# A change to a kernel

A Trainium2 kernel in raw Bass. Each change is traced through the code before it is run; then its result is given, and at the end why.

## The inputs

From the reference program:

~~~python
kernel_name = 'mk_cond_seq_d1_seqx_r4_31f89e'
~~~

The reference program's inputs, by name, type and shape:

~~~text
x: float32 [8, 512, 256]
cond_2048: float32 [8, 512]
mask_BxSx1_fk1: float32 [8, 512, 1]
L0_cond_ln_w: float32 [256]
L0_cond_ln_b: float32 [256]
L0_cond_Wq: float32 [256, 256]
L0_cond_bq: float32 [256]
L0_cond_Wk: float32 [256, 256]
L0_cond_bk: float32 [256]
L0_cond_Wv: float32 [256, 256]
L0_cond_bv: float32 [256]
L0_cond_W_emb: float32 [512, 512]
L0_cond_b_emb: float32 [512]
L0_cond_ln2_w: float32 [256]
L0_cond_ln2_b: float32 [256]
L0_cond_W_out: float32 [256, 256]
L0_cond_b_out: float32 [256]
~~~

## The kernel

This version passes the check below. Parts that the changes do not touch are left out, as marked.

~~~python
from contextlib import ExitStack
import concourse.bass as bass
from concourse import mybir
ALU = mybir.AluOpType
ACT = mybir.ActivationFunctionType
AX = mybir.AxisListType
F32 = mybir.dt.float32
F32R = mybir.dt.float32r
I32 = mybir.dt.int32
P = 128
HEADS = 8
EPS = 1e-5
# ... lines 13 to 15 left out
NEWTON = 3
NEWTON_OPS = 4
def block(nc, x, cond, mask, ln_w, ln_b, Wq, bq, Wk, bk, Wv, bv, W_emb, b_emb, ln2_w, ln2_b, W_out, b_out, out):
    B, S, D = x.shape
    TE = cond.shape[1]
    T = S // P
    C = D // P
    DH = D // HEADS
    HC = P // DH
# ... lines 25 to 30 left out
    with ExitStack() as ctx:
        def sb(name, shape, dt=F32):
            return ctx.enter_context(nc.sbuf_tensor(name, shape, dt))
        def sem(name):
            return ctx.enter_context(nc.semaphore(name))
        bank = [ctx.enter_context(nc.psum_tensor(f"bank{n}", [P, 512], F32)) for n in range(8)]
        K_BANKS = [0, 1]
        QV_BANKS = [2, 3, 4, 5]
        KT_BANKS = [0, 1]
        YT_BANKS = [6, 7]
        QT_BANKS = [2, 3]
        ATT_BANK = 0
# ... lines 43 to 48 stand in the diff
        head_block = sb("head_block", [P, HC, DH])
        ones = sb("ones", [P, P], F32R)
        wk_raw = sb("wk_raw", [P, C, D])
        wk_hi, wk_lo = sb("wk_hi", [P, C, D], F32R), sb("wk_lo", [P, C, D], F32R)
        wqv_raw = sb("wqv_raw", [P, C, 2 * D])
        wqv_hi, wqv_lo = sb("wqv_hi", [P, C, 2 * D], F32R), sb("wqv_lo", [P, C, 2 * D], F32R)
        wo_raw = sb("wo_raw", [P, C, D])
        wo_hi, wo_lo = sb("wo_hi", [P, C, D], F32R), sb("wo_lo", [P, C, D], F32R)
# ... lines 57 to 76 left out
        mod_scale, mod_shift = sb("mod_scale", [P, C, B]), sb("mod_shift", [P, C, B])
        mask_col = sb("mask_col", [P, B, T])
        x_all = sb("x_all", [P, B, T, D])
# ... lines 80 to 82 left out
        stats2, mv2, var2, rstd2, newt2 = (sb("stats2", [P, T, 6]), sb("mv2", [P, T, 2]), sb("var2", [P, T]),
                                           sb("rstd2", [P, T]), sb("newt2", [P, T]))
# ... lines 85 to 90 left out
        k_sb, v_sb = sb("k_sb", [P, T, D]), sb("v_sb", [P, T, D])
        q_max = sb("q_max", [P, T, HEADS])
        q_exp = sb("q_exp", [P, T, D])
        qT = sb("qT", [P, C, S])
        att = sb("att", [P, C, P + HC])
        q_rsum = sb("q_rsum", [P, T, HEADS])
        y_sb = sb("y_sb", [P, T, D])
        mean_rstd, y_bias = sb("mean_rstd", [P, T]), sb("y_bias", [P, T])
        h_full, h_tanh = sb("h_full", [P, C, S]), sb("h_tanh", [P, C, S])
        h_hi, h_lo = sb("h_hi", [P, C, S], F32R), sb("h_lo", [P, C, S], F32R)
        x_in, half_x_in, mask_in, stored = sem("x_in"), sem("half_x_in"), sem("mask_in"), sem("stored")
        cond_in, wk_in, wqv_in, wo_in, rows_in, bias_rows_in, emb_in, maskcol_in, bo_in = (
            sem("cond_in"), sem("wk_in"), sem("wqv_in"), sem("wo_in"), sem("rows_in"), sem("bias_rows_in"), sem("emb_in"),
            sem("maskcol_in"), sem("bo_in"))
        ident_zero, ident_ready, consts_ready = sem("ident_zero"), sem("ident_ready"), sem("consts_ready")
        cols_mm, cols_ready = sem("cols_mm"), sem("cols_ready")
        w_hi_ready, w_lo_ready, newton_step = sem("w_hi_ready"), sem("w_lo_ready"), sem("newton_step")
        bias_col_mm, bias_row_mm, bias_step, bias_ready = (
            sem("bias_col_mm"), sem("bias_row_mm"), sem("bias_step"), sem("bias_ready"))
        cond_tanh_ready, cond_silu_ready, cond_T_mm, cond_T_ready, emb_mm, emb_step, mod_ready = (
            sem("cond_tanh_ready"), sem("cond_silu_ready"), sem("cond_T_mm"), sem("cond_T_ready"), sem("emb_mm"),
            sem("emb_step"), sem("mod_ready"))
        xT_mm, k_mm, qv_mm, kT_mm, qT_mm, att_mm, y_mm, yT_mm, o_mm = (
            sem("xT_mm"), sem("k_mm"), sem("qv_mm"), sem("kT_mm"), sem("qT_mm"), sem("att_mm"), sem("y_mm"),
            sem("yT_mm"), sem("o_mm"))
        ln1_step, seed1, xhat_ready, xT_lo_ready = sem("ln1_step"), sem("seed1"), sem("xhat_ready"), sem("xT_lo_ready")
        k_masked, k_step, k_bias_ready = sem("k_masked"), sem("k_step"), sem("k_bias_ready")
        q_max_ready, q_shifted = sem("q_max_ready"), sem("q_shifted")
# ... lines 119 to 124 stand in the diff
        mask_ready, newton1_step, rstd1_ready, newton2_step, rstd2_ready, yhat_ready, h_lo_ready, x_biased = (
            sem("mask_ready"), sem("newton1_step"), sem("rstd1_ready"), sem("newton2_step"), sem("rstd2_ready"),
            sem("yhat_ready"), sem("h_lo_ready"), sem("x_biased"))
        mean_rstd_ready, y_bias_ready = sem("mean_rstd_ready"), sem("y_bias_ready")
        passed = sem("passed")
        program = ctx.enter_context(nc.Block())
# ... lines 131 to 134 left out
        def _(sp):
# ... lines 136 to 138 left out
            def load_mask(n):
                sp.dma_start(mask_raw[:], mask_rows[bass.ds(n, 1)].broadcast_to([P, S])).then_inc(mask_in, 16)
            def store(n):
                sp.wait_ge(out_ready, n * C + C)
                sp.dma_start(out_rows[bass.ds(n, 1)].rearrange("a p n -> (a p) n"),
                             x_all[:, bass.ds(n, 1)].rearrange("p a t d -> p (a t d)")).then_inc(stored, 16)
            half = T // 2
            for b, arrived in enumerate((half_x_in, x_in)):
                sp.dma_start(x_all[:, 0, b * half:(b + 1) * half, :].rearrange("p t d -> p (t d)"),
                             x_rows[0][:, b * half * D:(b + 1) * half * D]).then_inc(arrived, 16)
# ... lines 149 to 153 left out
            sp.dma_start(wqv_raw[:, :, 0:D], Wq.rearrange("(c p) n -> p c n", p=P)).then_inc(wqv_in, 16)
            sp.dma_start(wqv_raw[:, :, D:2 * D], Wv.rearrange("(c p) n -> p c n", p=P)).then_inc(wqv_in, 16)
            sp.dma_start(bqv_in[:, 0:D], bq.rearrange("(a d) -> a d", a=1)).then_inc(bias_rows_in, 16)
            sp.dma_start(bqv_in[:, D:2 * D], bv.rearrange("(a d) -> a d", a=1)).then_inc(bias_rows_in, 16)
            load_mask(0)
            sp.dma_start(mask_col[:], mask.rearrange("b (p t) o -> p b (t o)", t=T)).then_inc(maskcol_in, 16)
            sp.dma_start(bo_all[:], b_out.rearrange("(a d) -> a d", a=1).broadcast_to([P, D])).then_inc(bo_in, 16)
# ... lines 161 to 176 left out
            for b in range(2):
                sp.wait_ge(out_ready, C * (B - 1) + b + 1)
                tiles = slice(b * T // 2, (b + 1) * T // 2)
                sp.dma_start(out_rows[B - 1][:, tiles.start * D:tiles.stop * D],
                             x_all[:, B - 1, tiles].rearrange("p t d -> p (t d)")).then_inc(stored, 16)
            sp.wait_ge(stored, 16 * (B + 1))
        @program.tensor
        def _(pe):
            def split_product(out_ap, stationary, moving, last=None, before=None):
                for c in range(C):
                    if before is not None:
                        before(c)
                    s_hi, s_lo = stationary(c)
                    m_hi, m_lo = moving(c)
                    nc.tensor.matmul(out_ap, lhsT=s_hi, rhs=m_hi, start=c == 0, stop=False)
                    nc.tensor.matmul(out_ap, lhsT=s_hi, rhs=m_lo, start=False, stop=False)
                    ins = nc.tensor.matmul(out_ap, lhsT=s_lo, rhs=m_hi, start=False, stop=c == C - 1 and last is None)
                if last is not None:
                    if before is not None:
                        before(C)
                    ins = nc.tensor.matmul(out_ap, lhsT=last[0], rhs=last[1], start=False, stop=True)
                return ins
            def tokens(t):
                return slice(t * P, (t + 1) * P)
            def channels(c):
                return slice(c * P, (c + 1) * P)
# ... lines 203 to 221 left out
            def next_project_k(n):
                pe.wait_ge(xT_lo_ready, n * C + C)
                project_k(n, 0)
                pe.wait_ge(y_ready, n * T - T + 1)
                project_k(n, 1)
            def project_qv(n, t, first):
# ... lines 228 to 230 left out
                if not first and t < 2:
                    pe.wait_ge(y_ready, n * T - T + t + 2)
                split_product(bank[QV_BANKS[t]][:, :],
                              lambda c: (xT_hi[:, c, tokens(t)], xT_lo[:, c, tokens(t)]),
                              lambda c: (wqv_hi[:, c, :], wqv_lo[:, c, :]),
                              last=(ones[:], bqv_parts[:]), before=await_bias if first else None).then_inc(qv_mm, 1)
            def transpose_k(n, out):
                if out:
                    pe.wait_ge(out_ready, n * C - C)
# ... lines 240 to 246 left out
            def transpose_y(n, first=False):
                if first:
                    pe.wait_ge(emb_step, 1)
                pe.wait_ge(yhat_ready, n * T + T)
                for c in range(C):
                    for t in range(T):
                        ins = nc.tensor.transpose(bank[YT_BANKS[c]][:, tokens(t)], y_sb[:, t, channels(c)], ident[:])
                    ins.then_inc(yT_mm, 1)
            def transpose_q(n):
                pe.wait_ge(q_exp_ready, n * T + T)
                pe.wait_ge(v_ready, n * T + 2)
                for c in range(C):
                    for t in range(T):
                        ins = nc.tensor.transpose(bank[QT_BANKS[c]][:, tokens(t)], q_exp[:, t, channels(c)], ident[:])
                    ins.then_inc(qT_mm, 1)
            def attend_k_v(n):
                pe.wait_ge(k_low_ready, n + 1)
                pe.wait_ge(k_high_ready, n + 1)
                pe.wait_ge(v_ready, n * T + T)
                for c in range(C):
                    for t in range(T):
                        ins = nc.tensor.matmul(bank[ATT_BANK][:, channels(c)], lhsT=k_sb[:, t, channels(c)],
                                               rhs=v_sb[:, t, channels(c)], start=t == 0, stop=t == T - 1)
# ... lines 270 to 295 stand in the diff
                    for c in range(C):
                        ins = nc.tensor.matmul(bank[BIAS_COL_BANK][:, m:m + 1], lhsT=wk_raw[:, c, channels(m)],
                                               rhs=ln_b_col[:, c:c + 1], start=c == 0, stop=c == C - 1)
                ins.then_inc(bias_col_mm, 1)
            def bias_row():
# ... lines 301 to 318 left out
            def step(i, number=2, last=False):
                first, second = number == 0, number == 1
                project_qv(i, 0, first)
                project_qv(i, 1, first)
                if second:
                    embed()
                if number >= 2:
                    project_out(i - 2)
                project_qv(i, 2, first)
                project_qv(i, 3, first)
                transpose_k(i, number >= 2)
                if not first:
                    transpose_y(i - 1, second)
                transpose_q(i)
                attend_k_v(i)
                if not last:
                    transpose_x(i + 1)
                attend_q(i, first)
                if not last:
                    next_project_k(i + 1)
            pe.wait_ge(ident_ready, 1)
            pe.wait_ge(rows_in, 16 * len(vectors))
            nc.tensor.transpose(bank[COLS_BANK][:, 0:VR], vec_rows[:], ident[0:VR, 0:VR]).then_inc(cols_mm, 1)
# ... lines 342 to 348 left out
            pe.wait_ge(cond_T_ready, 1)
            first_project_k(1)
            pe.wait_ge(w_lo_ready, 2)
            step(0, number=0)
            step(1, number=1)
# ... lines 354 to 362 stand in the diff
                await_then(dve, step_sem, n * 4 + 1)
                for t in range(T):
                    ins = nc.vector.bn_aggr(mv[:, t, :], stats[:, t, :])
                ins.then_inc(step_sem, 1)
            def add_eps(n, mv, var, step_sem):
                dve.wait_ge(step_sem, n * 4 + 2)
                nc.vector.tensor_scalar(var[:], mv[:, :, 1], EPS, None, ALU.add).then_inc(step_sem, 1)
# ... lines 370 to 372 left out
            def guess(n, bits, rstd, step_sem, seed_sem):
                dve.wait_ge(step_sem, n * 4 + 4)
                nc.vector.tensor_scalar(rstd[:].bitcast(I32), bits[:], -1.0, float(RSQRT_MAGIC), ALU.mult,
                                        ALU.add).then_inc(seed_sem, 1)
            def newton_stages(count, var, rstd, work, ready):
                def square():
                    nc.vector.tensor_tensor(work[:], rstd[:], rstd[:], ALU.mult).then_inc(newton_step, 1)
                def half_product():
                    nc.vector.scalar_tensor_tensor(out=work[:], in0=work[:], scalar=-0.5, in1=var[:], op0=ALU.mult,
                                                   op1=ALU.mult).then_inc(newton_step, 1)
                def correct():
                    return nc.vector.scalar_tensor_tensor(out=rstd[:], in0=work[:], scalar=1.5, in1=rstd[:], op0=ALU.add,
                                                          op1=ALU.mult)
                def stage(s, at):
                    if at or s:
                        dve.wait_ge(newton_step, count + 3 * s + at)
                    (square, half_product)[at]()
                def corrected(s):
                    dve.wait_ge(newton_step, count + 3 * s + 2)
                    correct().then_inc(newton_step if s < NEWTON - 1 else ready, 1)
                return [stage_of for s in range(NEWTON) for stage_of in
                        (lambda s=s: stage(s, 0), lambda s=s: stage(s, 1), lambda s=s: corrected(s))]
# ... lines 395 to 407 left out
            def y_stages(n):
                return [lambda: average(n, stats2, mv2, ln2_step), lambda: add_eps(n, mv2, var2, ln2_step),
                        lambda: halve_bits(n, var2, bits2, ln2_step), lambda: guess(n, bits2, rstd2, ln2_step, seed2)]
            def normalise_x(n):
                dve.wait_ge(rstd1_ready, n + 1)
                for t in range(T):
                    nc.vector.tensor_scalar(xhat[:, t, :], x_all[:, bass.ds(n, 1), t, :].rearrange("p a d -> p (a d)"),
                                            mv1[:, t, 0:1], rstd1[:, t:t + 1], ALU.subtract, ALU.mult).then_inc(xhat_ready, 1)
            def rest_of_xT(n):
                for c in range(C):
                    dve.wait_ge(xT_hi_ready, n * C + c + 1)
                    nc.vector.tensor_tensor(xT_lo[:, c, :], bank[XT_BANKS[c]][:, :], xT_hi[:, c, :].bitcast(F32),
                                            ALU.subtract).then_inc(xT_lo_ready, 1)
            def mask_k(n, c):
                dve.wait_ge(mask_ready, n + 1)
                await_then(dve, k_mm, n * C + c + 1)
                nc.vector.tensor_tensor_reduce(k_exp[:, c, :], bank[K_BANKS[c]][:, :],
                                               mask_add[:].rearrange("p t s -> p (t s)"), 1.0, LOWEST,
                                               ALU.add, ALU.max, k_max[:, c:c + 1]).then_inc(k_masked, 1)
            def shift_k(n):
                dve.wait_ge(k_masked, n * C + C)
                nc.vector.tensor_tensor(k_shift[:], k_max[:], bk_col[:], ALU.add).then_inc(k_step, 1)
            def bias_k(n):
                dve.wait_ge(k_step, n + 1)
                nc.vector.tensor_tensor(k_bias[:], bk_col[:], k_shift[:], ALU.subtract).then_inc(k_bias_ready, 1)
            def shift_q(n, t):
                q = bank[QV_BANKS[t]][:, 0:D].rearrange("p (h d) -> p h d", h=HEADS)
                dve.wait_ge(qv_mm, n * T + t + 1)
                nc.vector.tensor_reduce(q_max[:, t, :], q, AX.X, ALU.max).then_inc(q_max_ready, 1)
                dve.wait_ge(q_max_ready, n * T + t + 1)
                nc.vector.tensor_tensor(q_exp[:, t, :].rearrange("p (h d) -> p h d", h=HEADS), q,
                                        q_max[:, t, :].unsqueeze(2).to_broadcast([P, HEADS, DH]),
                                        ALU.subtract).then_inc(q_shifted, 1)
            def copy_k(n):
                dve.wait_ge(kT_mm, n * 2 + 1)
                nc.vector.tensor_copy(k_sb[:, 0:2, :].rearrange("p t d -> p (t d)"), bank[KT_BANKS[0]][:, :]).then_inc(k_low_ready, 1)
            def invert_k_sum(n):
                dve.wait_ge(k_exp_ready, n * C + C)
                nc.vector.reciprocal(k_rsum[:], k_sum[:]).then_inc(rsum_ready, 1)
            def normalise_att(n):
                dve.wait_ge(rsum_ready, n + 1)
                dve.wait_ge(att_mm, n + 1)
                for c in range(C):
# ... lines 451 to 471 stand in the diff
                                               op0=ALU.add, op1=ALU.mult).then_inc(h_ready, 1)
            def add_out(n, b):
                dve.wait_ge(x_biased, n + 1)
                dve.wait_ge(o_mm, n * 2 + b + 1)
                rows = x_all[:, bass.ds(n, 1), 2 * b:2 * b + 2, :].rearrange("p a t d -> p (a t d)")
                nc.vector.tensor_tensor(rows, bank[O_BANKS[b]][:, :], rows, ALU.add).then_inc(out_ready, 1)
# ... lines 478 to 483 left out
            def rest_of_wo():
                dve.wait_ge(w_hi_ready, 3)
                nc.vector.tensor_tensor(wo_lo[:], wo_raw[:], wo_hi[:].bitcast(F32), ALU.subtract).then_inc(w_lo_ready, 1)
            def copy_cols():
                dve.wait_ge(cols_mm, 1)
                nc.vector.tensor_copy(vec_cols[:], bank[COLS_BANK][:, 0:VR]).then_inc(cols_ready, 1)
            def key_bias():
                dve.wait_ge(bias_col_mm, 1)
                nc.vector.tensor_tensor(bk_col[:], bank[BIAS_COL_BANK][:, 0:C], bk_in[:], ALU.add).then_inc(bias_ready, 1)
            def query_value_bias():
# ... lines 494 to 496 left out
                nc.vector.tensor_tensor(bqv_row[:], bank[BIAS_ROW_BANK][0:1, :], bqv_in[:], ALU.add).then_inc(bias_step, 1)
# ... lines 498 to 500 left out
                nc.vector.tensor_tensor(bqv_parts[32:33, :], bqv_row[:], bqv_parts[0:1, :].bitcast(F32),
                                        ALU.subtract).then_inc(bias_ready, 1)
            def silu_cond():
                dve.wait_ge(cond_tanh_ready, 1)
                nc.vector.scalar_tensor_tensor(out=cond_silu2[:], in0=cond_tanh[:], scalar=1.0, in1=cond_sb[:],
                                               op0=ALU.add, op1=ALU.mult).then_inc(cond_silu_ready, 1)
            def copy_cond_T():
                dve.wait_ge(cond_T_mm, 1)
                nc.vector.tensor_copy(cond_T[:].rearrange("p k b -> p (k b)"), bank[COND_T_BANK][:, 0:KE * B]).then_inc(cond_T_ready, 1)
            def modulation():
# ... lines 511 to 515 left out
                dve.wait_ge(emb_step, 1)
                nc.vector.tensor_scalar(half_gain[:], emb_T[:, 0:C, :], 1.0, 0.5, ALU.add, ALU.mult)
                nc.vector.tensor_scalar(half_shift[:], emb_T[:, C:2 * C, :], 0.5, None, ALU.mult).then_inc(emb_step, 1)
                dve.wait_ge(emb_step, 2)
                for c in range(C):
                    nc.vector.tensor_scalar(mod_scale[:, c, :], half_gain[:, c, :], ln2_w_col[:, c:c + 1], None, ALU.mult)
# ... lines 522 to 534 stand in the diff
                if second:
                    modulation()
                shift_q(i, 2)
                shift_q(i, 3)
                copy_k(i)
                invert_k_sum(i)
                if stats:
                    x_statistics(i + 2)
                    x_stage[0]()
                if not first:
                    gate_h(i - 1, 0)
                if stats:
                    x_stage[1]()
# ... lines 548 to 573 stand in the diff
            silu_cond()
            dve.wait_ge(seed1, 1)
            newton_x = newton_stages(0, var1, rstd1, newt1, rstd1_ready)
            for stage in newton_x[:3]:
                stage()
            copy_cols()
            for stage in newton_x[3:]:
# ... lines 581 to 592 left out
            mask_k(0, 1)
            shift_k(0)
            bias_k(0)
            step(0, number=0)
            rest_of_wo()
            step(1, number=1)
# ... lines 599 to 611 stand in the diff
                for c in range(C):
                    act.wait_ge(xT_mm, n * C + c + 1)
                    nc.scalar.activation(xT_hi[:, c, :], bank[XT_BANKS[c]][:, :], ACT.Copy).then_inc(xT_hi_ready, 1)
            def exp_k(n):
                act.wait_ge(k_bias_ready, n + 1)
                for c in range(C):
                    nc.scalar.activation(k_exp[:, c, :], k_exp[:, c, :], ACT.Exp, bias=k_bias[:, c:c + 1],
                                         accum_out=k_sum[:, c:c + 1]).then_inc(k_exp_ready, 1)
            def exp_q_and_mask_v(n, t):
                act.wait_ge(q_shifted, n * T + t + 1)
                nc.scalar.activation(q_exp[:, t, :], q_exp[:, t, :], ACT.Exp).then_inc(q_exp_ready, 1)
                nc.scalar.activation(v_sb[:, t, :], bank[QV_BANKS[t]][:, D:2 * D], ACT.Copy,
                                     scale=mask_col[:, bass.ds(n, 1), t:t + 1].rearrange("p a t -> p (a t)")).then_inc(v_ready, 1)
            def normalise_y(n):
                act.wait_ge(y_bias_ready, n + 1)
                for t in range(T):
                    nc.scalar.activation(y_sb[:, t, :], y_sb[:, t, :], ACT.Identity, scale=rstd2[:, t:t + 1],
                                         bias=y_bias[:, t:t + 1]).then_inc(yhat_ready, 1)
            def copy_k(n):
                act.wait_ge(kT_mm, n * 2 + 2)
                nc.scalar.activation(k_sb[:, 2:4, :].rearrange("p t d -> p (t d)"), bank[KT_BANKS[1]][:, :],
                                     ACT.Copy).then_inc(k_high_ready, 1)
            def copy_qT(n):
                for c in range(C):
                    act.wait_ge(qT_mm, n * C + c + 1)
                    nc.scalar.activation(qT[:, c, :], bank[QT_BANKS[c]][:, :], ACT.Copy).then_inc(qT_ready, 1)
            def modulate(n, c):
                scale = mod_scale[:, c, bass.ds(n, 1)]
                shift = mod_shift[:, c, bass.ds(n, 1)]
                act.wait_ge(yT_mm, n * C + c + 1)
                nc.scalar.activation(h_full[:, c, :], bank[YT_BANKS[c]][:, :], ACT.Identity, scale=scale, bias=shift)
                nc.scalar.activation(h_tanh[:, c, :], bank[YT_BANKS[c]][:, :], ACT.Tanh, scale=scale, bias=shift).then_inc(tanh_ready, 1)
            def split_hi_h(n):
# ... lines 645 to 651 stand in the diff
                    normalise_y(i - 1)
                exp_q_and_mask_v(i, 2)
                exp_q_and_mask_v(i, 3)
                copy_k(i)
                if second:
                    act.wait_ge(mod_ready, 1)
# ... lines 658 to 670 stand in the diff
            act.wait_ge(cols_ready, 1)
            for arrived, raw, hi in ((16, wk_raw, wk_hi), (32, wqv_raw, wqv_hi)):
                act.wait_ge(wk_in if raw is wk_raw else wqv_in, arrived)
                for c in range(C):
                    ins = nc.scalar.activation(hi[:, c, :], raw[:, c, :], ACT.Copy, scale=ln_w_col[:, c:c + 1])
                ins.then_inc(w_hi_ready, 1)
            split_hi_x(0)
            act.wait_ge(wo_in, 16)
            nc.scalar.activation(wo_hi[:], wo_raw[:], ACT.Copy).then_inc(w_hi_ready, 1)
            act.wait_ge(maskcol_in, 16)
            exp_k(0)
            step(0, first=True)
# ... lines 683 to 693 stand in the diff
                pool.wait_ge(mask_in, n * 16 + 16)
                if again:
                    await_then(pool, k_masked, n * C)
                nc.gpsimd.tensor_scalar(mask_add[:], mask_raw[:].rearrange("p (s t) -> p t s", t=T), -1.0, -MASKED,
                                        ALU.add, ALU.mult).then_inc(mask_ready, 1)
            def newton(n, var, rstd, work, seed_sem, step_sem, ready_sem):
# ... lines 700 to 702 left out
                for s in range(NEWTON):
# ... lines 704 to 706 left out
                    nc.gpsimd.tensor_tensor(work[:], rstd[:], rstd[:], ALU.mult).then_inc(step_sem, 1)
                    pool.wait_ge(step_sem, done * steps + at + 1)
                    nc.gpsimd.tensor_tensor(work[:], work[:], var[:], ALU.mult).then_inc(step_sem, 1)
                    await_then(pool, step_sem, done * steps + at + 2)
                    nc.gpsimd.tensor_scalar(work[:], work[:], -0.5, 1.5, ALU.mult, ALU.add).then_inc(step_sem, 1)
                    pool.wait_ge(step_sem, done * steps + at + 3)
                    ins = nc.gpsimd.tensor_tensor(rstd[:], rstd[:], work[:], ALU.mult)
                    ins.then_inc(step_sem if s < NEWTON - 1 else ready_sem, 1)
            def newton_x(n):
                newton(n, var1, rstd1, newt1, seed1, newton1_step, rstd1_ready)
            def newton_y(n):
                newton(n, var2, rstd2, newt2, seed2, newton2_step, rstd2_ready)
                pool.wait_ge(rstd2_ready, n + 1)
                nc.gpsimd.tensor_tensor(mean_rstd[:], mv2[:, :, 0], rstd2[:], ALU.mult).then_inc(mean_rstd_ready, 1)
                await_then(pool, mean_rstd_ready, n + 1)
                nc.gpsimd.tensor_scalar(y_bias[:], mean_rstd[:], -1.0, None, ALU.mult).then_inc(y_bias_ready, 1)
            def bias_x(n):
# ... lines 724 to 738 stand in the diff
                    rest_of_h(i - 1)
                newton_y(i)
            nc.gpsimd.memset(ident[:], 0.0).then_inc(ident_zero, 1)
            pool.wait_ge(ident_zero, 1)
            nc.gpsimd.affine_select(out=ident[:], in_=ident[:], compare_op=ALU.not_equal, fill=1.0, base=0,
                                    pattern=[[-1, P]], channel_multiplier=1).then_inc(ident_ready, 1)
# ... lines 745 to 754 left out
            prepare_mask(0, again=False)
            pool.wait_ge(bo_in, 16)
            bias_x(0)
            newton_x(1)
            step(0, first=True)
# ... lines 760 to 767 stand in the diff
def kernel(**inputs):
    import numpy as np
    import concourse.bacc as bacc
    from concourse.bass_utils import run_bass_kernel_spmd
    nc = bacc.Bacc("TRN2", target_bir_lowering=False, num_devices=1)
# ... lines 773 to 782 left out
~~~

## The check

Each version is built for the chip and then run in the instruction-level simulator with its race detector on. The run must end, and the outputs must be finite and agree with the reference within bounds. A version can fail by a data race, a semaphore race, a deadlock, NaN or inf, wrong values, a read of memory that it has not written, or a refusal by the build. The simulator fills memory that was never written with NaN and refuses most reads of bytes that still belong to an earlier tile.

## Change 1, to the kernel above

~~~diff
--- before.py
+++ after.py
@@ -43,6 +43,7 @@
         XT_BANKS = [4, 5]
         O_BANKS = [0, 1]
         Y_BANKS = [1, 2, 3, 6]
+        LAST_O_BANKS = [2, 3, 4, 5]
         COLS_BANK, COND_T_BANK, BIAS_COL_BANK, BIAS_ROW_BANK = 0, 1, 7, 6
         EMB_BANK = 7
         ident = sb("ident", [P, P])
@@ -119,6 +120,7 @@
         k_low_ready, rsum_ready, att_ready = sem("k_low_ready"), sem("rsum_ready"), sem("att_ready")
         y_rsum_ready, y_ready, ln2_step, seed2 = sem("y_rsum_ready"), sem("y_ready"), sem("ln2_step"), sem("seed2")
         h_ready, out_ready = sem("h_ready"), sem("out_ready")
+        z_ready, last_h_lo_ready = sem("z_ready"), sem("last_h_lo_ready")
         xT_hi_ready, k_exp_ready, q_exp_ready, v_ready, k_high_ready, qT_ready, tanh_ready, h_hi_ready = (
             sem("xT_hi_ready"), sem("k_exp_ready"), sem("q_exp_ready"), sem("v_ready"), sem("k_high_ready"),
             sem("qT_ready"), sem("tanh_ready"), sem("h_hi_ready"))
@@ -270,26 +272,47 @@
                 ins.then_inc(att_mm, 1)
             def attend_q(n, first):
                 pe.wait_ge(qT_ready, n * C + C)
-                pe.wait_ge(att_ready, n * C + C)
                 for t in range(T):
                     if t == 3 and not first:
                         pe.wait_ge(tanh_ready, n * C - C + 1)
                     for c in range(C):
+                        if t == 0:
+                            pe.wait_ge(att_ready, n * C + c + 1)
                         ins = nc.tensor.matmul(bank[Y_BANKS[t]][:, c * (P + HC):(c + 1) * (P + HC)],
                                                lhsT=qT[:, c, tokens(t)], rhs=att[:, c, :], start=True, stop=True)
                     ins.then_inc(y_mm, 1)
-            def project_out(n, at_end=False):
-                pe.wait_ge(h_lo_ready, n * C + C)
-                if at_end:
-                    pe.wait_ge(out_ready, n * C)
-                else:
-                    pe.wait_ge(k_masked, n * C + 3 * C)
-                for t in range(T):
-                    ins = split_product(bank[O_BANKS[t // 2]][:, (t % 2) * D:(t % 2 + 1) * D],
+            def project_out_half(b):
+                for t in (2 * b, 2 * b + 1):
+                    ins = split_product(bank[O_BANKS[b]][:, (t % 2) * D:(t % 2 + 1) * D],
                                         lambda c: (h_hi[:, c, tokens(t)], h_lo[:, c, tokens(t)]),
                                         lambda c: (wo_hi[:, c, :], wo_lo[:, c, :]))
-                    if t % 2 == 1:
-                        ins.then_inc(o_mm, 1)
+                ins.then_inc(o_mm, 1)
+            def project_out(n):
+                pe.wait_ge(h_lo_ready, n * C + C)
+                pe.wait_ge(k_masked, n * C + 3 * C)
+                for b in range(2):
+                    project_out_half(b)
+            def last_transpose_y(n):
+                for c in range(C):
+                    for t in range(T):
+                        if c == 0:
+                            pe.wait_ge(yhat_ready, n * T + t + 1)
+                        ins = nc.tensor.transpose(bank[YT_BANKS[c]][:, tokens(t)], y_sb[:, t, channels(c)], ident[:])
+                    ins.then_inc(yT_mm, 1)
+            def last_project_out(n):
+                for c in range(C):
+                    pe.wait_ge(h_hi_ready, n * C + c + 1)
+                    for t in range(T):
+                        o = bank[LAST_O_BANKS[t]][:, 0:D]
+                        nc.tensor.matmul(o, lhsT=h_hi[:, c, tokens(t)], rhs=wo_hi[:, c, :], start=c == 0, stop=False)
+                        nc.tensor.matmul(o, lhsT=h_hi[:, c, tokens(t)], rhs=wo_lo[:, c, :], start=False, stop=False)
+                pe.wait_ge(h_lo_ready, n * C + 1)
+                pe.wait_ge(last_h_lo_ready, 1)
+                for t in range(T):
+                    for c in range(C):
+                        ins = nc.tensor.matmul(bank[LAST_O_BANKS[t]][:, 0:D], lhsT=h_lo[:, c, tokens(t)],
+                                               rhs=wo_hi[:, c, :], start=False, stop=c == C - 1)
+                    ins.then_inc(o_mm, 1)
             def bias_columns():
                 pe.wait_ge(wk_in, 16)
                 for m in range(C):
@@ -354,9 +377,11 @@
             with pe.Fori(2, B - 1) as i:
                 step(i)
             step(B - 1, last=True)
-            project_out(B - 2, at_end=True)
-            transpose_y(B - 1)
-            project_out(B - 1, at_end=True)
+            pe.wait_ge(h_lo_ready, (B - 2) * C + C)
+            project_out_half(0)
+            last_transpose_y(B - 1)
+            project_out_half(1)
+            last_project_out(B - 1)
         @program.vector
         def _(dve):
             def average(n, stats, mv, step_sem):
@@ -451,21 +476,60 @@
                     nc.vector.scalar_tensor_tensor(out=att[:, c, 0:P], in0=bank[ATT_BANK][:, c * P:(c + 1) * P],
                                                    scalar=k_rsum[:, c:c + 1], in1=head_block[:].rearrange("p h d -> p (h d)"),
                                                    op0=ALU.mult, op1=ALU.mult).then_inc(att_ready, 1)
+            def y_parts(t):
+                return bank[Y_BANKS[t]][:, 0:C * (P + HC)].rearrange("p (c n) -> p c n", c=C)
+            def invert_q_sums(n, t):
+                dve.wait_ge(y_mm, n * T + t + 1)
+                nc.vector.reciprocal(q_rsum[:, t, :].rearrange("p (c h) -> p c h", c=C),
+                                     y_parts(t)[:, :, P:P + HC]).then_inc(y_rsum_ready, 1)
+            def divide_y(n, t):
+                dve.wait_ge(y_rsum_ready, n * T + t + 1)
+                nc.vector.tensor_tensor(y_sb[:, t, :].rearrange("p (c h d) -> p c h d", c=C, h=HC),
+                                        y_parts(t)[:, :, 0:P].rearrange("p c (h d) -> p c h d", h=HC),
+                                        q_rsum[:, t, :].rearrange("p (c h) -> p c h", c=C).unsqueeze(3).to_broadcast([P, C, HC, DH]),
+                                        ALU.mult).then_inc(y_ready, 1)
+            def y_statistics(n, t):
+                dve.wait_ge(y_ready, n * T + t + 1)
+                ins = nc.vector.bn_stats(stats2[:, t, :], y_sb[:, t, :])
+                if t == T - 1:
+                    ins.then_inc(ln2_step, 1)
             def normalise_y(n):
-                for t in range(T):
-                    y = bank[Y_BANKS[t]][:, 0:C * (P + HC)].rearrange("p (c n) -> p c n", c=C)
-                    dve.wait_ge(y_mm, n * T + t + 1)
-                    nc.vector.reciprocal(q_rsum[:, t, :].rearrange("p (c h) -> p c h", c=C), y[:, :, P:P + HC]).then_inc(y_rsum_ready, 1)
-                    dve.wait_ge(y_rsum_ready, n * T + t + 1)
-                    nc.vector.tensor_tensor(y_sb[:, t, :].rearrange("p (c h d) -> p c h d", c=C, h=HC),
-                                            y[:, :, 0:P].rearrange("p c (h d) -> p c h d", h=HC),
-                                            q_rsum[:, t, :].rearrange("p (c h) -> p c h", c=C).unsqueeze(3).to_broadcast([P, C, HC, DH]),
-                                            ALU.mult).then_inc(y_ready, 1)
-            def y_statistics(n):
-                for t in range(T):
-                    dve.wait_ge(y_ready, n * T + t + 1)
-                    ins = nc.vector.bn_stats(stats2[:, t, :], y_sb[:, t, :])
-                ins.then_inc(ln2_step, 1)
+                invert_q_sums(n, 0)
+                for t in range(T):
+                    if t < T - 1:
+                        invert_q_sums(n, t + 1)
+                    divide_y(n, t)
+            def normalise_y_with_statistics(n):
+                invert_q_sums(n, 0)
+                for t in range(T):
+                    if t < T - 1:
+                        invert_q_sums(n, t + 1)
+                    divide_y(n, t)
+                    if t:
+                        y_statistics(n, t - 1)
+                y_statistics(n, T - 1)
+            def last_yhat(n):
+                dve.wait_ge(rstd2_ready, n + 1)
+                for t in range(T):
+                    nc.vector.tensor_scalar(y_sb[:, t, :], y_sb[:, t, :], mv2[:, t, 0:1], rstd2[:, t:t + 1],
+                                            ALU.subtract, ALU.mult).then_inc(yhat_ready, 1)
+            def last_z(n, c):
+                dve.wait_ge(yT_mm, n * C + c + 1)
+                nc.vector.tensor_scalar(h_full[:, c, :], bank[YT_BANKS[c]][:, :], mod_scale[:, c, n:n + 1],
+                                        mod_shift[:, c, n:n + 1], ALU.mult, ALU.add).then_inc(z_ready, 1)
+            def last_rest_of_h(n, c):
+                dve.wait_ge(h_hi_ready, n * C + c + 1)
+                nc.vector.tensor_tensor(h_lo[:, c, :], h_full[:, c, :], h_hi[:, c, :].bitcast(F32),
+                                        ALU.subtract).then_inc(last_h_lo_ready, 1)
+            def last_add_out(n, t):
+                dve.wait_ge(o_mm, n * 2 + t + 1)
+                ins = nc.vector.tensor_tensor(x_all[:, n, t, :], bank[LAST_O_BANKS[t]][:, 0:D], x_all[:, n, t, :], ALU.add)
+                if t % 2:
+                    ins.then_inc(out_ready, 1)
+            def copy_qT(n):
+                for c in range(C):
+                    dve.wait_ge(qT_mm, n * C + c + 1)
+                    nc.vector.tensor_copy(qT[:, c, :], bank[QT_BANKS[c]][:, :]).then_inc(qT_ready, 1)
             def gate_h(n, c):
                 dve.wait_ge(tanh_ready, n * C + c + 1)
                 nc.vector.scalar_tensor_tensor(out=h_full[:, c, :], in0=h_tanh[:, c, :], scalar=1.0, in1=h_full[:, c, :],
@@ -522,13 +586,12 @@
                     ins = nc.vector.scalar_tensor_tensor(out=mod_shift[:, c, :], in0=half_gain[:, c, :], scalar=ln2_b_col[:, c:c + 1],
                                                          in1=half_shift[:, c, :], op0=ALU.mult, op1=ALU.add)
                 ins.then_inc(mod_ready, 1)
-            def step(i, number=2, stats=True, last=False):
+            def step(i, number=2, stats=True):
                 first, second = number == 0, number == 1
                 x_stage, y_stage = x_stages(i + 2), y_stages(i)
                 shift_q(i, 0)
                 shift_q(i, 1)
-                if not last:
-                    normalise_x(i + 1)
+                normalise_x(i + 1)
                 if number >= 2:
                     add_out(i - 2, 0)
                     add_out(i - 2, 1)
@@ -548,26 +611,52 @@
                 normalise_att(i)
                 if stats:
                     x_stage[2]()
-                if not last:
-                    rest_of_xT(i + 1)
+                rest_of_xT(i + 1)
                 if stats:
                     x_stage[3]()
                 normalise_y(i)
                 if not first:
                     gate_h(i - 1, 1)
-                y_statistics(i)
-                if not last:
-                    mask_k(i + 1, 0)
+                for t in range(T):
+                    y_statistics(i, t)
+                mask_k(i + 1, 0)
                 y_stage[0]()
-                if not last:
-                    mask_k(i + 1, 1)
+                mask_k(i + 1, 1)
                 y_stage[1]()
-                if not last:
-                    shift_k(i + 1)
+                shift_k(i + 1)
                 y_stage[2]()
-                if not last:
-                    bias_k(i + 1)
+                bias_k(i + 1)
                 y_stage[3]()
+            def last_step(i):
+                shift_q(i, 0)
+                shift_q(i, 1)
+                add_out(i - 2, 0)
+                add_out(i - 2, 1)
+                shift_q(i, 2)
+                shift_q(i, 3)
+                copy_k(i)
+                invert_k_sum(i)
+                copy_qT(i)
+                gate_h(i - 1, 0)
+                normalise_att(i)
+                gate_h(i - 1, 1)
+                normalise_y_with_statistics(i)
+                for stage in y_stages(i):
+                    stage()
+                dve.wait_ge(seed2, i + 1)
+                for stage in newton_stages(3 * NEWTON - 1, var2, rstd2, newt2, rstd2_ready):
+                    stage()
+                last_yhat(i)
+                add_out(i - 1, 0)
+                for c in range(C):
+                    last_z(i, c)
+                dve.wait_ge(z_ready, C)
+                for c in range(C):
+                    gate_h(i, c)
+                add_out(i - 1, 1)
+                last_rest_of_h(i, 1)
+                for t in range(T):
+                    last_add_out(i, t)
             x_statistics(0, halves=True)
             for stage in x_stages(0):
                 stage()
@@ -599,13 +688,7 @@
             with dve.Fori(2, B - 2) as i:
                 step(i)
             step(B - 2, stats=False)
-            step(B - 1, stats=False, last=True)
-            for b in range(2):
-                add_out(B - 2, b)
-            for c in range(C):
-                gate_h(B - 1, c)
-            for b in range(2):
-                add_out(B - 1, b)
+            last_step(B - 1)
         @program.scalar
         def _(act):
             def split_hi_x(n):
@@ -645,7 +728,7 @@
                 for c in range(C):
                     act.wait_ge(h_ready, n * C + c + 1)
                     nc.scalar.activation(h_hi[:, c, :], h_full[:, c, :], ACT.Copy).then_inc(h_hi_ready, 1)
-            def step(i, first=False, second=False, last=False):
+            def step(i, first=False, second=False):
                 exp_q_and_mask_v(i, 0)
                 exp_q_and_mask_v(i, 1)
                 if not first:
@@ -658,13 +741,26 @@
                 if not first:
                     modulate(i - 1, 0)
                 copy_qT(i)
-                if not last:
-                    split_hi_x(i + 1)
+                split_hi_x(i + 1)
                 if not first:
                     modulate(i - 1, 1)
                     split_hi_h(i - 1)
-                if not last:
-                    exp_k(i + 1)
+                exp_k(i + 1)
+            def last_step(i):
+                exp_q_and_mask_v(i, 0)
+                exp_q_and_mask_v(i, 1)
+                normalise_y(i - 1)
+                exp_q_and_mask_v(i, 2)
+                exp_q_and_mask_v(i, 3)
+                copy_k(i)
+                modulate(i - 1, 0)
+                modulate(i - 1, 1)
+                split_hi_h(i - 1)
+                for c in range(C):
+                    act.wait_ge(yT_mm, i * C + c + 1)
+                    nc.scalar.activation(h_tanh[:, c, :], bank[YT_BANKS[c]][:, :], ACT.Tanh, scale=mod_scale[:, c, i:i + 1],
+                                         bias=mod_shift[:, c, i:i + 1]).then_inc(tanh_ready, 1)
+                split_hi_h(i)
             act.dma_start(cond_sb[:], cond).then_inc(cond_in, 16)
             act.wait_ge(cond_in, 16)
             nc.scalar.activation(cond_tanh[:], cond_sb[:], ACT.Tanh, scale=0.5).then_inc(cond_tanh_ready, 1)
@@ -683,11 +779,7 @@
             step(1, second=True)
             with act.Fori(2, B - 1) as i:
                 step(i)
-            step(B - 1, last=True)
-            normalise_y(B - 1)
-            for c in range(C):
-                modulate(B - 1, c)
-            split_hi_h(B - 1)
+            last_step(B - 1)
         @program.gpsimd
         def _(pool):
             def prepare_mask(n, again=True):
@@ -724,15 +816,14 @@
                 pool.wait_ge(xhat_ready, n * T + T)
                 rows = x_all[:, bass.ds(n, 1), :, :].rearrange("p a t d -> p (a t) d")
                 nc.gpsimd.tensor_tensor(rows, rows, bo_all[:].unsqueeze(1).to_broadcast([P, T, D]), ALU.add).then_inc(x_biased, 1)
-            def rest_of_h(n):
-                for c in range(C):
+            def rest_of_h(n, chunks=C):
+                for c in range(chunks):
                     pool.wait_ge(h_hi_ready, n * C + c + 1)
                     nc.gpsimd.tensor_tensor(h_lo[:, c, :], h_full[:, c, :], h_hi[:, c, :].bitcast(F32),
                                             ALU.subtract).then_inc(h_lo_ready, 1)
-            def step(i, first=False, stats=True, last=False):
-                if not last:
-                    prepare_mask(i + 1)
-                    bias_x(i + 1)
+            def step(i, first=False, stats=True):
+                prepare_mask(i + 1)
+                bias_x(i + 1)
                 if stats:
                     newton_x(i + 2)
                 if not first:
@@ -760,8 +851,8 @@
             with pool.Fori(1, B - 2) as i:
                 step(i)
             step(B - 2, stats=False)
-            step(B - 1, stats=False, last=True)
-            rest_of_h(B - 1)
+            rest_of_h(B - 2)
+            rest_of_h(B - 1, chunks=1)
 _INS = ["x", "cond_2048", "mask_BxSx1_fk1", "L0_cond_ln_w", "L0_cond_ln_b", "L0_cond_Wq", "L0_cond_bq", "L0_cond_Wk",
         "L0_cond_bk", "L0_cond_Wv", "L0_cond_bv", "L0_cond_W_emb", "L0_cond_b_emb", "L0_cond_ln2_w", "L0_cond_ln2_b",
         "L0_cond_W_out", "L0_cond_b_out"]
~~~

### Trace

1. Hunks in order.
   - Constants: `LAST_O_BANKS = [2, 3, 4, 5]`.
   - Semaphores: `z_ready` and `last_h_lo_ready`.
   - PE: `attend_q` waits on `att_ready` per chunk. `project_out` is split into `project_out_half(b)`. `last_transpose_y` and `last_project_out` are new, and the PE tail is reordered.
   - DVE: `normalise_y` is split up and interleaved. `last_yhat`, `last_z`, `last_rest_of_h`, `last_add_out`, `copy_qT` and `last_step` are new. The old DVE tail is gone.
   - ACT: `last_step` is new, with no `copy_qT`, and with Tanh only for the last batch.
   - Pool: step B-1 is dropped, then `rest_of_h(B - 2)` and `rest_of_h(B - 1, chunks=1)` follow. The buffers touched include `y_sb`, `h_full`, `h_tanh`, `h_hi`, `h_lo`, `qT`, `x_all` and `rstd2`.
   - Shape note: C = 2 and T = 4, as `for b in range(2)` with C out increments, four `QV_BANKS` and two `K_BANKS` show.

2. `attend_q`: could bank 0 (ATT) be overwritten before DVE has read it? At t=0 the c=1 matmul waits for `n * C + 2`, so both reads of bank 0 end before PE goes on. The c=0 matmul writes bank 1, whose KT copy was awaited through `k_high_ready`. This hunk holds.

3. `normalise_y`: DVE issues invert 0, invert 1, divide 0, invert 2, divide 1, and so on. Invert 3 precedes divide 2 and needs `y_mm` for t=3, which PE holds behind `tanh_ready >= n*C - 1`. ACT raises that in `modulate(i - 1, 0)`, from `yT_mm` of the previous batch, with no need of a divide. No cycle arises. `q_rsum` is separate per t, and `ln2_step` rises once at t = T-1, as before.

4. PE tail, first half: the wait `out_ready, n * C` was removed. Does anything still keep bank 0 from being overwritten before `add_out(B-3)`? Step B-1 runs `transpose_k` with `pe.wait_ge(out_ready, n * C - C)`, which is (B-2)*C and covers batches up to B-3. ATT's reads of bank 0 are covered by step 2. `project_out_half(0)` touches bank 0 only.

5. Bank 1 is also `Y_BANKS[0]`. `project_out_half(1)` comes after `last_transpose_y`, which waits for every `yhat_ready`. DVE raises those after all divides, so bank 1 is free by then. Bank 6 (`Y_BANKS[3]`, `YT_BANKS[0]`) is covered by the same waits. Bank 7's earlier reader, `modulate(B-2, 1)`, is upstream of `h_lo_ready`, on which PE waited.

6. Newton on DVE: the first call with count 0 raises `newton_step` 3+3+2 = 8 times, and `3 * NEWTON - 1` is 8. The second call waits 9, 10 and so on up to 16, which match its increments. `rstd2_ready` has B-1 Pool increments, then one from DVE. DVE passes `gate_h(B-2)` first, which follows ACT's use of Pool's `y_bias_ready`, so the wait for B is met only by its own increment.

7. `qT_ready` gets its last two increments from DVE. PE awaited ACT's earlier ones, and `qT_mm` of B-1 follows `attend_q(B-2)` in PE order. Overwriting `qT` is therefore safe.

8. `last_z` writes `h_full` for B-1. Are the readers of B-2's `h_full` done? It waits on `yT_mm`, and PE raised that after `pe.wait_ge(h_lo_ready, (B - 2) * C + C)`. So Pool and ACT have both read `h_full`. `h_tanh` is likewise free, since ACT passed `split_hi_h(i - 1)`.

9. Now `h_hi` and `h_lo`. The new PE order is `project_out_half(0)`, `last_transpose_y(B - 1)`, `project_out_half(1)`. The last of these reads `h_hi[:, c, tokens(t)]` and `h_lo[:, c, tokens(t)]` of batch B-2 for t = 2 and 3, after `yT_mm` has already been raised for B-1. What holds back the next writer of those bytes?

10. ACT's writer is `split_hi_h(i)` in `last_step`: `act.wait_ge(h_ready, n * C + c + 1)`, then `nc.scalar.activation(h_hi[:, c, :], ...)`. Its wait for c=0 is (B-1)*2+1, raised by `gate_h(i, 0)`. That gate needs `tanh_ready`, raised by ACT after `yT_mm`, and `z_ready`, raised by DVE after `yT_mm`. Neither depends on any PE instruction after the transposes.

11. Could an earlier DVE wait close it? The DVE order is `add_out(i - 1, 0)`, `last_z` twice, the two `gate_h(i, c)`, and only then `add_out(i - 1, 1)`. The first waits for `o_mm` (B-2)*2+1, which is half 0. The wait for half 1, (B-2)*2+2, stands after both gates. So `h_ready` can reach 2B while PE is still inside the twelve matmuls of half 1. ACT has no `o_mm` wait of its own. The old tail issued all of `project_out(B - 2)` before `transpose_y(B - 1)`, so the old `yT_mm` wait covered this.

12. Could PE's in-order completion help? The Trainium skill's tensor engine page says MATMULs start and complete in program order, but that makes an increment cover only earlier matmuls. The transposes precede half 1, so `yT_mm` says nothing of it. The overwrite of `h_hi` columns 256 to 511 is therefore unordered against the PE reads.

13. Pool has the same gap: `rest_of_h(B - 1, chunks=1)` waits only on `h_hi_ready` and then writes `h_lo[:, 0, :]`, which half 1 also reads. DVE's `last_rest_of_h(i, 1)` stands after `add_out(i - 1, 1)`, so chunk 1 of `h_lo` is ordered.

14. PSUM: `last_z` (DVE) and the new Tanh (ACT) both read bank `YT_BANKS[c]` on the same `yT_mm` value, with nothing between them. The Trainium skill's PSUM page says a ScalarE read with a VectorE read on one bank and quadrant collides too. Whether the race detector flags read against read is not stated, but it points to the same class of fault.

15. Remaining places: `last_project_out` opens one group per bank 2 to 5, each with a single start. `o_mm` rises four times, matching `n * 2 + t + 1`. `out_ready` rises at t = 1 and 3, matching the stores. `last_add_out` lacks an `x_biased` wait, but Pool's `bias_x(B-1)` precedes `newton_y(B-2)`, on whose chain DVE depends. No deadlock shows.

16. The fault met first is the unordered overwrite of `h_hi` by ACT (and of `h_lo` chunk 0 by Pool) against PE's `project_out_half(1)`. It is an ordering gap on every schedule, even if the timing happens to give right values. The shared bank read of step 14 strengthens the same forecast: the race detector should report a data race.

Verdict before the run: it fails with a data race (chance of passing: 6 in 100).

### Result

The version failed with a data race.

~~~text
PsumBankConflict: PSUM bank conflict (core 0): Activation READ(bank6) and the earlier DVE READ(bank6) both use PSUM bank 6, partitions 0-31, and nothing orders them: the earlier instruction is DVE instruction #506 and engine Activation is only synchronized with DVE instructions through #504.
Prior Instruction I-1498 : DVE TensorScalarPtr wait:S[yT_mm]>=15 out=[dt.float32@h_full_set:[[1024, 128], [1, 512]]] in=[dt.float32@bank6_set:[[512, 128], [1, 512]], dt.float32@mod_scale_set+7:[[16, 128], [1, 1]], dt.float32@mod_shift_set+7:[[16, 128], [1, 1]]] op0=AluOpType.mult reverse0=False op1=AluOpType.add reverse1=False apply_transpose=False is_tensor_scalar_addr=False is_scalar_tensor_tensor=False is_tensor_tensor_scan=False negate_second_output=False  update:S[z_ready]++1
Current Instruction I-1748 : ACT Activation wait:S[yT_mm]>=15 out=[dt.float32@h_tanh_set:[[1024, 128], [1, 512]]] in=[dt.float32@bank6_set:[[512, 128], [1, 512]], dt.float32@mod_shift_set+7:[[16, 128], [1, 1]], dt.float32@mod_scale_set+7:[[16, 128], [1, 1]], 0] func=ActivationFunctionType.Tanh  update:S[tanh_ready]++1
~~~

## Trying a fix

Step 14 found it: `last_z` is DVE #506, and ACT's Tanh knows DVE only through #504; both read bank 6 at `yT_mm` 15. Tanh must await `z_ready`. The overwrite of steps 9 to 13 needs `add_out(i - 1, 1)` ahead of both gates.

~~~diff
--- before.py
+++ after.py
@@ -651,8 +651,8 @@
                 for c in range(C):
                     last_z(i, c)
+                add_out(i - 1, 1)
                 dve.wait_ge(z_ready, C)
                 for c in range(C):
                     gate_h(i, c)
-                add_out(i - 1, 1)
                 last_rest_of_h(i, 1)
                 for t in range(T):
@@ -758,5 +758,5 @@
                 split_hi_h(i - 1)
                 for c in range(C):
-                    act.wait_ge(yT_mm, i * C + c + 1)
+                    act.wait_ge(z_ready, c + 1)
                     nc.scalar.activation(h_tanh[:, c, :], bank[YT_BANKS[c]][:, :], ACT.Tanh, scale=mod_scale[:, c, i:i + 1],
                                          bias=mod_shift[:, c, i:i + 1]).then_inc(tanh_ready, 1)
~~~

`z_ready` reaches c + 1 only after DVE has read that bank, and carries PE's transposes along. With `add_out(i - 1, 1)` first, both gates follow half 1, so ACT's `h_hi` write and Pool's `h_lo` write do too. PE's half 1 needs only `yhat_ready`, already raised, so no cycle arises. The remaining risk is another unordered pair in the long new tail that this message hid. Chance of passing: 85 in 100.

The patched version passed the check.

The run confirms that the conflict on bank 6 is gone and that the check finds no other fault in the patched version, which carries both edits; that version was not run on a chip. The patch cures the fault and gives up the overlap of the two reads. The moved `add_out(i - 1, 1)` was not run alone, so it is not proven; by the printed lines an `o_mm` wait on ACT for half 1 before `split_hi_h(i)` would serve too, so the overwrite does not need this move in particular. "needs only `yhat_ready`" is false: PE's tail first waits for `h_lo_ready`. That wait is passed before `yT_mm` rises for `last_z`, so there is still no cycle.

## Why change 1 failed

The deciding rule is on the Trainium skill's PSUM page: two engines on one bank and quadrant must be ordered, reads against reads included. The removed tail was protected because ACT's `modulate` did both reads, Identity then Tanh, on one engine.

A chip would meet the fault when the two reads overlap in time: that page measured ScalarE-read with VectorE-read raising `PSUM_COLLISION`, mostly with wrong data. This kernel was not run on a chip.

The trace in hindsight. The forecast was right, but its leading cause was not the one reported. Step 14 named the reported kind of pair and its common `yT_mm` value. Step 16 is false in "The fault met first is the unordered overwrite of `h_hi`": the first report is the bank 6 read pair, whose Tanh stands before `split_hi_h(i)` on ACT.

Step 14's doubt about read against read is settled: the checker refuses it. The `h_hi` and `h_lo` overwrite of steps 9 to 13 follows from the printed lines, but no run shows it. The patched version orders it by placing `add_out(i - 1, 1)` before both gates.

To carry over. When a change lets two engines access one PSUM bank in the same quadrant, check that a chain of semaphore waits orders the two accesses, even if both only read. A shared wait on the producer does not order them.
